# A change to a kernel

A Trainium2 kernel in raw Bass. Each change is traced through the code before it is run; then its result is given, and at the end why.

## The inputs

From the reference program:

~~~python
kernel_name = 'mk_xattn_seq_d2_seqx_r8_0c1eec'
~~~

The reference program's inputs, by name, type and shape:

~~~text
x: float32 [4, 256, 256]
ctx_2048: float32 [4, 1601, 256]
mask_Bx1xSxS2_ff0: float32 [4, 1, 256, 1601]
L0_xattn_Wq: float32 [256, 256]
L0_xattn_bq: float32 [256]
L0_xattn_Wk: float32 [256, 64]
L0_xattn_bk: float32 [64]
L0_xattn_Wv: float32 [256, 64]
L0_xattn_bv: float32 [64]
L0_xattn_Wo: float32 [256, 256]
L0_xattn_bo: float32 [256]
L0_xattn_gamma: float32 [256]
L0_xattn_beta: float32 [256]
L1_xattn_ln1_w: float32 [256]
L1_xattn_ln1_b: float32 [256]
L1_xattn_ln2_w: float32 [256]
L1_xattn_ln2_b: float32 [256]
L1_xattn_maa_x: float32 [256]
L1_xattn_maa_w: float32 [256]
L1_xattn_maa_k: float32 [256]
L1_xattn_maa_v: float32 [256]
L1_xattn_maa_r: float32 [256]
L1_xattn_maa_g: float32 [256]
L1_xattn_maa_w1: float32 [256, 160]
L1_xattn_maa_w2: float32 [5, 32, 256]
L1_xattn_time_decay: float32 [256]
L1_xattn_decay_w1: float32 [256, 64]
L1_xattn_decay_w2: float32 [64, 256]
L1_xattn_faaaa: float32 [32, 8, 1]
L1_xattn_Wr: float32 [256, 256]
L1_xattn_Wk: float32 [256, 256]
L1_xattn_Wv: float32 [256, 256]
L1_xattn_Wg: float32 [256, 256]
L1_xattn_Wo: float32 [256, 256]
L1_xattn_gn_w: float32 [256]
L1_xattn_gn_b: float32 [256]
L1_xattn_fmaa_k: float32 [256]
L1_xattn_fmaa_r: float32 [256]
L1_xattn_fWk: float32 [256, 256]
L1_xattn_fWr: float32 [256, 256]
L1_xattn_fWv: float32 [256, 256]
~~~

## The kernel

This version passes the check below. Parts that the changes do not touch are left out, as marked.

~~~python
from contextlib import ExitStack
import concourse.bass as bass
from concourse import mybir
ALU = mybir.AluOpType
ACT = mybir.ActivationFunctionType
AX = mybir.AxisListType
F32 = mybir.dt.float32
BF16 = mybir.dt.bfloat16
I32 = mybir.dt.int32
P = 128
B, L, C = 4, 256, 256
S = 1601
NH, KVH, HD = 32, 8, 8
GROUPS = NH // KVH
LT = L // P
CT = C // P
ST = -(-S // P)
SLAST = S - (ST - 1) * P
UNITS = KVH // 2
UH = 2 * GROUPS
SPLIT = 64
TERMS = 6
BANK = 512
SCALE = HD ** -0.5
NEG = -3.0e38
EPS0, EPS1 = 1e-6, 1e-5
Q_PART = (0, 0, 1, 1, 0, 2)
K_PART = (0, 1, 0, 1, 2, 0)
# ... lines 29 to 35 stand in the diff
E_PER_UNIT = E_PER_TILE * ST
E_PER_BATCH = E_PER_UNIT * UNITS
CTX_ROUNDS, KV_ROUNDS = -(-ST // 2), -(-ST // 4)
PREP = ([("ctxT", n, "act") for n in range(CTX_ROUNDS)] + [("xT", 0, "act"), ("q", 0, "dve")]
        + [("kv", n, "dve") for n in range(KV_ROUNDS)])
for _u in range(UNITS):
    PREP += [("qT", _u, "act"), ("kT", 2 * _u, "act"), ("kT", 2 * _u + 1, "dve")]
PREP_ACT = sum(r[2] == "act" for r in PREP)
PREP_DVE = len(PREP) - PREP_ACT
BEFORE_UNITS = len(PREP) - 3 * UNITS
def emptied(n):
    return sum(r[2] == "act" for r in PREP[:n]), sum(r[2] == "dve" for r in PREP[:n])
def count(batch, per_batch, n):
    reg, more = batch
    return more * per_batch + n if reg is None else reg * per_batch + (more * per_batch + n)
MIXES, DM, DD = 5, 32, 64
TURNED = ("Wk", "Wv", "Wr", "Wg", "Wo", "fWk", "fWr", "fWv")
VECTORS = ("ln1_w", "ln1_b", "ln2_w", "ln2_b", "maa_x", "maa_w", "maa_k", "maa_v", "maa_r", "maa_g",
           "time_decay", "faaaa", "gn_w", "gn_b", "fmaa_k", "fmaa_r")
LEAD, TURN = 4, 2
UNIT_LENGTH = 32
EXP_AT, VALUES_AT = (0.05, 0.1, 0.35, 0.55), 0.35
AHEAD = LEAD + 2
def order():
    tile = UNIT_LENGTH / ST
    items = []
    def add(at, *item):
        items.append((at, item))
    for g in range(UNITS + 2):
        for n in range(A_PER_UNIT):
            add(UNIT_LENGTH * g + n * UNIT_LENGTH / A_PER_UNIT, "max", g // UNITS, g % UNITS, n)
        if g <= UNITS:
            add(UNIT_LENGTH * (g + 1) + TURN - 0.9, "turn", g // UNITS, g % UNITS, 0)
    start, end = UNIT_LENGTH + AHEAD, UNIT_LENGTH * (UNITS + 1) + AHEAD
    for u in range(UNITS):
        after = UNIT_LENGTH * (u + 1) + LEAD
        for t in range(ST):
            for j in range(E_PER_TILE):
                add(after + tile * (t + EXP_AT[j]) + 0.1, "exp", 0, u, (t, j))
            if t:
                add(after + tile * (t + VALUES_AT), "values", 0, u, t - 1)
        add(after + UNIT_LENGTH + 0.05, "values", 0, u, ST - 1)
        add(after + UNIT_LENGTH + 0.06, "copy", 0, u, 0)
        add(after + UNIT_LENGTH + (2 * tile if u < UNITS - 1 else 1.5), "normal", 0, u, 0)
    def turned(at, batch, u):
        for k in range(3):
            add(at + 2 * k + 0.5, "prep", batch, 0, BEFORE_UNITS + 3 * u + k)
        add(at + 5.5, "v_copy", batch, u, 0)
    turned(start + 1, 0, UNITS - 1)
    at = start + 14
# ... lines 86 to 98 left out
    after = UNIT_LENGTH * UNITS
    for lt in range(LT):
# ... lines 101 to 131 left out
def build(nc, a, out):
    with ExitStack() as whole:
        def sb(name, shape, dt):
            return whole.enter_context(nc.sbuf_tensor(name, shape, dt))
        def sem(name):
            return whole.enter_context(nc.semaphore(name))
        held = {
# ... lines 139 to 151 left out
            "s0": sb("s0", [P, CT, B, HD], F32),
# ... lines 153 to 158 left out
def load_second_part(eng, held, loads_in, a):
# ... lines 160 to 173 left out
    for b in range(B):
        pairs.append((held["state_nat"][2 * b:2 * b + 2, :], a["ctx"][b, 0:2, :]))
        pairs.append((held["s0"][:, :, b, :],
# ... lines 177 to 183 left out
    for shape in ([HD, NH // 2, HD],
                  [HD, NH // 2, HD],
                  [NH // 2, HD],
                  [NH // 2, HD],
                  [1]):
        size = 1
        for n in shape:
            size *= n
        view = place[:, at:at + size]
        if len(shape) == 3:
            view = view.rearrange("p (t h s) -> p t h s", t=shape[0], h=shape[1])
        elif len(shape) == 2:
            view = view.rearrange("p (h s) -> p h s", h=shape[0])
        selectors.append(view)
        at += size
    return selectors
def attention(nc, sem, held, loads_in, a):
    x, ctx_in, mask, Wq, bq, Wk, bk, Wv, bv = (a[n] for n in ("x", "ctx", "mask", "Wq", "bq", "Wk0", "bk", "Wv0", "bv"))
    ident_f, o_nat = held["ident_f"], held["o_nat"]
    with ExitStack() as here:
        def sb(name, shape, dt):
            return here.enter_context(nc.sbuf_tensor(name, shape, dt))
        def psum(name, shape, dt):
            return here.enter_context(nc.psum_tensor(name, shape, dt))
        ident_b = sb("ident_b", [P, P], BF16)
        wq = sb("wq", [P, CT, C], F32)
        wkv = sb("wkv", [P, CT, 2 * KVH * HD], F32)
        bq_row = sb("bq_row", [P, C], F32)
        bkv_row = sb("bkv_row", [P, 2 * KVH * HD], F32)
        ones_col = sb("ones_col", [P, 1], F32)
        x_bat = sb("x_bat", [P, LT, C], F32)
        ctx_nat = held["ctx_nat"]
        ctx_t = sb("ctx_t", [P, CT, ST * P], F32)
        mask_max = sb("mask_max", [P, LT, S], F32)
        mask_exp = sb("mask_exp", [P, LT, S], F32)
        mask_abs = sb("mask_abs", [P, S], BF16)
        mask_sum = sb("mask_sum", [P, LT], F32)
        mask_any = sb("mask_any", [P, LT], F32)
        mask_flag = sb("mask_flag", [1, 1], I32)
        x_t = sb("x_t", [P, CT, L], F32)
        q_f = sb("q_f", [P, LT * C], F32)
        q_rest = sb("q_rest", [P, LT * C], F32)
        q_aug = sb("q_aug", [P, LT, NH, SPLIT], BF16)
        k_f = sb("k_f", [P, ST, KVH * HD], F32)
        k_rest = sb("k_rest", [P, ST * KVH * HD], F32)
        k_aug = sb("k_aug", [P, ST, KVH, SPLIT], BF16)
        v_f = sb("v_f", [P, ST, KVH * HD], F32)
        v_aug = sb("v_aug", [P, ST, KVH, 32], F32)
        q_t = sb("q_t", [P, UNITS, 2, GROUPS, L], BF16)
        k_t = sb("k_t", [P, UNITS, ST * P], BF16)
        max_part = sb("max_part", [P, LT, 2, GROUPS, CHUNKS_PER_ROW], F32)
        zeros = sb("zeros", [P, LT, 2, GROUPS], F32)
        neg_max = sb("neg_max", [P, LT, 2, GROUPS], F32)
        max_rest = sb("max_rest", [P, 2, LT, 2, GROUPS], F32)
        max_split = sb("max_split", [P, LT, 2, 3, GROUPS], BF16)
        max_t = sb("max_t", [24, L], BF16)
        probs = sb("probs", [P, 2, E_PER_TILE, BANK], F32)
# ... lines 241 to 247 stand in the diff
            return (ST * u + t) % 2
        def block_of(aug, term):
            return aug.rearrange("p t h c -> p (t h) c")[:, :, term * HD:(term + 1) * HD]
        def operand(what, i, src):
            src_b = src.bitcast(BF16)
            if what == "qT":
                return [(q_t[SPLIT * half:SPLIT * (half + 1), i, half].rearrange("p h l -> p (h l)"),
                         src_b[SPLIT * half:SPLIT * (half + 1), :]) for half in range(2)]
# ... lines 256 to 262 stand in the diff
        mask_exp_loaded = sem("mask_exp_loaded")
        v_copied = sem("v_copied")
        const_ready = sem("const_ready")
        bias_in = sem("bias_in")
        prep_full = sem("prep_full")
        prep_act = sem("prep_act")
        prep_dve = sem("prep_dve")
        operands_clear = sem("operands_clear")
        q_split = sem("q_split")
        k_split = sem("k_split")
        q_copied = sem("q_copied")
        k_copied = sem("k_copied")
        mask_summed = [sem(f"mask_summed{lt}") for lt in range(LT)]
        mask_counted = sem("mask_counted")
        mask_anyed = sem("mask_anyed")
        mask_flagged = sem("mask_flagged")
        max_full = sem("max_full")
        max_seen = sem("max_seen")
        flag_seen = sem("flag_seen")
        max_done = sem("max_done")
        max_ready = sem("max_ready")
        max_turned = sem("max_turned")
        max_copied = sem("max_copied")
        max_placed = sem("max_placed")
        sc_full = sem("sc_full")
        exp_done = sem("exp_done")
        pv_done = sem("pv_done")
        pv_copied = sem("pv_copied")
        o_turned = sem("o_turned")
        o_summed = sem("o_summed")
        bias_scaled = sem("bias_scaled")
        o_done = sem("o_done")
        o_free = sem("o_free")
        pool_step = sem("pool_step")
        selector_step = sem("selector_step")
        POOL_START, MAX_STEPS = 5, 5
        POOL_PER_BATCH = UNITS * MAX_STEPS
        with nc.Block() as block:
            @block.sync
            def _(sp):
                sp.dma_start(wkv[:, :, 0:KVH * HD], Wk.rearrange("(t p) n -> p t n", p=P)).then_inc(weights_in, 16)
                sp.dma_start(wkv[:, :, KVH * HD:], Wv.rearrange("(t p) n -> p t n", p=P)).then_inc(weights_in, 16)
                sp.dma_start(wq[:], Wq.rearrange("(t p) n -> p t n", p=P)).then_inc(weights_in, 16)
                sp.sem_inc(max_placed, 16)
                def load_context(b):
                    sp.dma_start(x_bat[:], x[b, :, :].rearrange("(t p) c -> p t c", p=P)).then_inc(ctx_loaded, 16)
                    sp.dma_start(ctx_nat[:, 0:ST - 1, :],
                                 ctx_in[b, 0:(ST - 1) * P, :].rearrange("(t p) c -> p t c", p=P)).then_inc(ctx_loaded, 16)
                    sp.dma_start(ctx_nat[0:SLAST, ST - 1, :], ctx_in[b, (ST - 1) * P:S, :]).then_inc(ctx_loaded, 16)
                def load_mask(b, lt):
                    sp.dma_start(mask_max[:, lt, :], mask[b, 0, lt * P:(lt + 1) * P, :]).then_inc(mask_loaded[lt], 16)
                def load_mask_exp(b):
                    sp.dma_start(mask_exp[:], mask[b, 0, :, :].rearrange("(t p) s -> p t s", p=P)).then_inc(mask_exp_loaded, 16)
                def place_maxima(batch, u):
                    sp.wait_ge(max_copied, count(batch, UNITS, u + 1))
                    for half in range(2):
                        row = SPLIT * half + TERMS * HD
                        sp.dma_start(q_t[row:row + 3, u, half, :, :], max_t[12 * half:12 * half + 12, :]).then_inc(max_placed, 16)
# ... lines 321 to 326 left out
                with sp.Fori(0, B - 1) as b:
                    sp.wait_ge(prep_act, b * PREP_ACT + (CTX_ROUNDS + 1))
                    load_context(b + 1)
                    for u in range(1, UNITS):
                        if u == UNITS - 1:
                            sp.wait_ge(max_done, b * A_PER_BATCH + (A_PER_BATCH - A_PER_UNIT // 2 + MAX_BUFFERS - 1))
# ... lines 333 to 335 left out
                    sp.wait_ge(max_done, b * A_PER_BATCH + (A_PER_BATCH + MAX_BUFFERS - 1))
# ... lines 337 to 340 left out
                    sp.wait_ge(sc_full, b * E_PER_BATCH + E_PER_BATCH)
# ... lines 342 to 415 left out
            def _(pe):
                pe.sem_inc(pv_done, 2)
                pe.sem_inc(o_turned, 1)
                pe.sem_inc(max_turned, 1)
                pe.wait_ge(const_ready, 1)
                pe.wait_ge(weights_in, 48)
                def prep(batch, n, ahead):
# ... lines 423 to 427 left out
                        else:
                            out = ring[n % 4]
# ... lines 430 to 437 left out
                                pe.wait_ge(ctx_loaded, count(batch, 48, 48))
                            for t in range(2 * i, min(2 * i + 2, ST)):
                                r = rows_of(t)
                                for j in range(CT):
                                    at = (2 * (t % 2) + j) * P
                                    mm = pe.transpose(out[:, at:at + r], ctx_nat[0:r, t, j * P:(j + 1) * P], ident_f[0:r, 0:r])
                        elif what == "xT":
                            for lt in range(LT):
                                for j in range(CT):
                                    mm = pe.transpose(out[:, j * L + lt * P:j * L + (lt + 1) * P],
                                                      x_bat[:, lt, j * P:(j + 1) * P], ident_f[:])
                        elif what == "q":
                            pe.wait_ge(prep_act, count(batch, PREP_ACT, CTX_ROUNDS + 1))
                            for lt in range(LT):
                                for j in range(CT):
                                    mm = pe.matmul(out[:, lt * C:(lt + 1) * C], x_t[:, j, lt * P:(lt + 1) * P], wq[:, j, :],
                                                   start=(j == 0), stop=(j == CT - 1))
                        elif what == "kv":
                            for t in range(4 * i, min(4 * i + 4, ST)):
                                r = rows_of(t)
                                for j in range(CT):
                                    mm = pe.matmul(out[0:r, (t % 4) * P:(t % 4 + 1) * P], ctx_t[:, j, t * P:t * P + r],
                                                   wkv[:, j, :], start=(j == 0), stop=(j == CT - 1))
                        elif what == "qT":
                            if i == 0:
                                pe.wait_ge(q_split, count(batch, 5, 5))
                                pe.wait_ge(q_copied, count(batch, 1, 1))
                            for hh in range(GROUPS):
                                for lt in range(LT):
                                    pair = q_aug[:, lt, UH * i + 2 * hh:UH * i + 2 * hh + 2, :].rearrange("p h c -> p (h c)")
                                    at = hh * L + lt * P
                                    mm = pe.transpose(out_b[:, at:at + P], pair, ident_b[:])
                        else:
                            if i == 0:
                                pe.wait_ge(k_split, count(batch, 5, 5))
                                pe.wait_ge(k_copied, count(batch, 1, 1))
                            for t in range(8 * (i % 2), min(8 * (i % 2) + 8, ST)):
                                r = rows_of(t) + rows_of(t) % 2
                                at = (t % 8) * P
                                mm = pe.transpose(out_b[:, at:at + r],
                                                  k_aug[0:r, t, i - i % 2:i - i % 2 + 2, :].rearrange("p h c -> p (h c)"), ident_b[0:r, 0:r])
                        mm.then_inc(prep_full, 1)
                def row_max(batch, u, n, first):
                    row, k = divmod(n, CHUNKS_PER_ROW)
                    lt, half, hh = row // UH, row // GROUPS % 2, row % GROUPS
                    a = A_PER_UNIT * u + n
                    if n == 0:
                        by_act, by_dve = emptied(BEFORE_UNITS + 3 * (u + 1))
                        pe.wait_ge(prep_act, count(batch, PREP_ACT, by_act))
                        pe.wait_ge(prep_dve, count(batch, PREP_DVE, by_dve))
# ... lines 488 to 494 stand in the diff
                                       k_t[:, u, s0:s1], start=True, stop=True)
                    mm.then_inc(max_full, 1)
                def turn_maxima(batch, u):
                    pe.wait_ge(pool_step, count(batch, POOL_PER_BATCH, POOL_START + MAX_STEPS * (u + 1)))
                    side_bank_free()
                    side_user[0] = ("turn", batch, u)
                    for lt in range(LT):
                        mm = pe.transpose(p_side[0:24, :].bitcast(BF16)[:, lt * P:(lt + 1) * P],
                                          max_split[:, lt].rearrange("p a k h -> p (a k h)"), ident_b[:])
                    mm.then_inc(max_turned, 1)
                def scores(batch, u, t, j, masked):
                    e = E_PER_UNIT * u + E_PER_TILE * t + j
                    half, r = j // 2, rows_of(t)
                    heads = slice(2 * (j % 2), 2 * (j % 2) + 2)
                    if t == 0 and j == 0:
# ... lines 510 to 517 stand in the diff
                            for lt in range(LT):
                                at = h * L + lt * P
                                mm = pe.matmul(out[:, at:at + P], mask_exp[:, lt, t * P:t * P + r], ident_f[:],
                                               start=False, stop=(lt == LT - 1 and h == 1))
# ... lines 522 to 528 stand in the diff
                    for j in range(4):
                        mm = pe.matmul(p_pv[32 * j:32 * j + 32, :], v_aug[0:r, t, 2 * u + j // 2, :], probs[0:r, t_buf(u, t), j, :],
                                       start=(t == 0), stop=(t == ST - 1), tile_position=(0, 32 * j))
                    mm.then_inc(pv_done, 1)
                def turn_output(batch, u):
                    pe.wait_ge(pv_copied, count(batch, UNITS, u + 2))
                    side_bank_free()
                    side_user[0] = ("normal", batch, u)
                    for lt in range(LT):
                        for e in range(2):
                            k = 2 * lt + e
                            mm = pe.transpose(p_side[:, k * P:(k + 1) * P], pv_sb[:, e * L + lt * P:e * L + (lt + 1) * P], ident_f[:])
                    mm.then_inc(o_turned, 1)
                def count_mask(batch):
                    pe.wait_ge(mask_anyed, count(batch, 1, 1))
                    side_bank_free()
                    side_user[0] = ("mask_count", batch, 0)
                    for lt in range(LT):
                        mm = pe.matmul(p_side[0:1, 0:1], mask_any[:, lt:lt + 1], ones_col[:], start=(lt == 0), stop=(lt == LT - 1))
                    mm.then_inc(mask_counted, 1)
                side_user = [None]
                def side_bank_free():
                    if side_user[0] is None:
                        return
                    kind, batch, n = side_user[0]
                    if kind == "prep":
                        if PREP[n][2] == "act":
                            pe.wait_ge(prep_act, count(batch, PREP_ACT, emptied(n + 1)[0]))
                        else:
                            pe.wait_ge(prep_dve, count(batch, PREP_DVE, emptied(n + 1)[1]))
                    elif kind == "mask_count":
                        pe.wait_ge(mask_flagged, count(batch, 1, 1))
                    elif kind == "turn":
                        pe.wait_ge(max_copied, count(batch, UNITS, n + 1))
                    elif kind == "normal":
                        pe.wait_ge(o_done, count(batch, UNITS, n + 2))
                    else:
                        pe.wait_ge(max_copied, count(batch, UNITS, 1))
                        pe.wait_ge(o_done, count(batch, UNITS, 1))
                def walk(items, reg, masked, more=0, first=False):
                    side_user[0] = None if first else ("step", (reg, more), 0)
                    for kind, batch, u, n in items:
                        batch = (reg, more + batch)
                        if kind == "max":
                            row_max(batch, u, n, first)
                        elif kind == "exp":
                            scores(batch, u, *n, masked)
                        elif kind == "values":
                            values(batch, u, n)
                        elif kind == "turn":
                            turn_maxima(batch, u)
                        elif kind == "normal":
                            turn_output(batch, u)
                        elif kind == "prep":
                            prep(batch, n, not first or n >= BEFORE_UNITS + 3)
                        elif kind == "mask_count":
                            count_mask(batch)
                def by_mask(items, reg, more=0):
                    pe.wait_ge(mask_flagged, count((reg, more), 1, 1))
                    pe.sem_inc(flag_seen, 1)
                    flag = pe.value_load(mask_flag[0:1, 0:1])
                    with pe.If(flag > 0):
                        walk(items, reg, True, more)
                    with pe.Else():
                        walk(items, reg, False, more)
                walk(FIRST_STEP, None, False, first=True)
                with pe.Fori(0, B - 1) as b:
                    by_mask(STEP, b)
                by_mask(LAST_STEP, None, B - 1)
            @block.scalar
            def _(act):
# ... lines 600 to 606 stand in the diff
                    for term, part in enumerate(parts):
                        first = parts.index(part)
                        if term != first:
                            act.wait_ge(split, count(batch, 5, 2 * part + 1))
                            last = act.activation(block_of(aug, term), block_of(aug, first), ACT.Copy)
                    last.then_inc(copied, 1)
                def prep(batch, n, ahead):
                    what, i, who = PREP[n]
                    if who != "act":
                        return
                    act.wait_ge(prep_full, count(batch, len(PREP), n + 1))
                    src = p_side[:] if ahead else ring[n % 4]
                    if what == "ctxT":
                        tiles = min(2, ST - 2 * i)
                        w = rows_of(2 * i)
                        ins = act.activation(
                            ctx_t[:, :, 2 * i * P:(2 * i + tiles) * P].rearrange("p j (t s) -> p t j s", s=P)[:, :, :, 0:w],
                            src[:, 0:tiles * CT * P].rearrange("p (t j s) -> p t j s", j=CT, s=P)[:, :, :, 0:w], ACT.Copy)
                    elif what == "xT":
                        ins = act.activation(x_t[:].rearrange("p j l -> p (j l)"), src, ACT.Copy)
                    else:
                        for to, of in operand(what, i, src):
                            ins = act.activation(to, of, ACT.Copy)
                    ins.then_inc(prep_act, 1)
                def exponential(batch, u, t, j):
                    r, e = rows_of(t), E_PER_UNIT * u + E_PER_TILE * t + j
# ... lines 633 to 639 stand in the diff
                        if kind == "exp":
                            exponential(batch, u, *n)
                        elif kind == "turn":
                            act.wait_ge(max_turned, count(batch, UNITS, u + 2))
                            act.wait_ge(max_placed, count(batch, 32 * UNITS, 32 * u + 16))
                            act.activation(max_t[:], p_side[0:24, :].bitcast(BF16)[:, 0:L], ACT.Copy).then_inc(max_copied, 1)
                        elif kind == "copy":
                            act.wait_ge(pv_done, count(batch, UNITS * ST, ST * (u + 1) + 2))
                            act.wait_ge(o_turned, count(batch, UNITS, u + 1))
                            act.activation(pv_sb[:], p_pv[:], ACT.Copy).then_inc(pv_copied, 1)
                        elif kind == "prep":
                            prep(batch, n, not first or n >= BEFORE_UNITS + 3)
                        elif kind == "copy_terms":
                            copy_terms(batch, u)
                        elif kind == "mask_sum":
                            act.wait_ge(mask_loaded[u], count(batch, 16, 16))
                            if not (first and u == 0):
                                act.wait_ge(mask_summed[1 - u], count(batch, 1, u))
                            act.activation(mask_abs[:], mask_max[:, u, :], ACT.Abs, accum_out=mask_sum[:, u:u + 1])\
                                .then_inc(mask_summed[u], 1)
                walk(FIRST_STEP, None, first=True)
                with act.Fori(0, B - 1) as b:
                    walk(STEP, b)
                walk(LAST_STEP, None, B - 1)
            @block.vector
            def _(dve):
                dve.sem_inc(max_done, MAX_BUFFERS - 1)
                dve.sem_inc(o_done, 1)
                dve.memset(q_aug[:], 0.0).then_inc(operands_clear, 1)
                dve.memset(k_aug[:], 0.0).then_inc(operands_clear, 1)
                dve.memset(k_f[:], 0.0).then_inc(operands_clear, 1)
                dve.memset(q_t[:], 0.0).then_inc(operands_clear, 1)
                dve.wait_ge(operands_clear, 4)
                dve.memset(k_aug[:, :, :, TERMS * HD:TERMS * HD + 3], 1.0).then_inc(operands_clear, 1)
                dve.wait_ge(const_ready, 1)
                dve.wait_ge(operands_clear, 5)
                dve.wait_ge(bias_in, 48)
                dve.tensor_scalar(bq_row[:], bq_row[:], SCALE, None, ALU.mult).then_inc(bias_scaled, 1)
                dve.wait_ge(bias_scaled, 1)
                def split(batch, which, step):
                    full, rest, aug, parts, done = (
                        (q_f[:], q_rest, q_aug[:], Q_PART, q_split),
                        (k_f[:].rearrange("p t n -> p (t n)"), k_rest, k_aug[:], K_PART, k_split))[which]
                    def left(k):
                        value = full if k == 0 else rest[:]
                        return value.rearrange("p (h d) -> p h d", d=HD)
                    k = step // 2
                    part = block_of(aug, parts.index(k))
                    if step:
                        dve.wait_ge(done, count(batch, 5, step))
                    else:
                        dve.wait_ge(prep_dve, count(batch, PREP_DVE, 1 + KV_ROUNDS if which else 1))
                    if step % 2 == 0:
                        dve.tensor_copy(part, left(k)).then_inc(done, 1)
                    else:
                        dve.tensor_tensor(left(k + 1), left(k), part, ALU.subtract).then_inc(done, 1)
                def prep(batch, n, ahead):
                    what, i, who = PREP[n]
                    if who != "dve":
                        return
                    dve.wait_ge(prep_full, count(batch, len(PREP), n + 1))
                    src = p_side[:] if ahead else ring[n % 4]
                    if what == "q":
                        for lt in range(LT):
                            for half in range(2):
                                def cols(ap, order):
                                    return ap.rearrange(order, u=UNITS, half=2, h=GROUPS)
                                ins = dve.scalar_tensor_tensor(
                                    out=cols(q_f[:, lt * C:(lt + 1) * C], "p (u h half d) -> p u h half d")[:, :, :, half, :],
                                    in0=cols(src[:, lt * C:(lt + 1) * C], "p (u half h d) -> p u half h d")[:, :, half, :, :],
                                    scalar=SCALE, in1=cols(bq_row[:], "p (u half h d) -> p u half h d")[:, :, half, :, :],
                                    op0=ALU.mult, op1=ALU.add)
                    elif what == "kT":
                        for to, of in operand(what, i, src):
                            ins = dve.tensor_copy(to, of)
                    else:
                        if i == 0 and ahead:
                            dve.wait_ge(v_copied, count(batch, UNITS, 0))
                        tiles, r, w = min(4, ST - 4 * i), rows_of(4 * i), KVH * HD
                        both = src[0:r, 0:tiles * P].rearrange("p (t n) -> p t n", n=P)
                        bias = bkv_row[0:r, :].unsqueeze(1).to_broadcast([r, tiles, P])
                        dve.tensor_tensor(k_f[0:r, 4 * i:4 * i + tiles, :], both[:, :, 0:w], bias[:, :, 0:w], ALU.add)
                        ins = dve.tensor_tensor(v_f[0:r, 4 * i:4 * i + tiles, :], both[:, :, w:], bias[:, :, w:], ALU.add)
                    ins.then_inc(prep_dve, 1)
                def row_max(batch, u, n, first):
                    row, k = divmod(n, CHUNKS_PER_ROW)
                    lt, half, hh = row // UH, row // GROUPS % 2, row % GROUPS
                    lo, hi = CHUNK_EDGES[k], CHUNK_EDGES[k + 1]
                    if u == 0 and n in (0, A_PER_UNIT // 2):
                        dve.wait_ge(mask_loaded[lt], count(batch, 16, 16))
                    if n == 0 and not (first and u == 0):
                        dve.wait_ge(max_ready, count(batch, UNITS, u))
                    dve.wait_ge(max_full, count(batch, A_PER_BATCH, A_PER_UNIT * u + n + 1))
                    dve.sem_inc(max_seen, 1)
                    sc = p_max[:, n % MAX_BUFFERS].rearrange("p a n -> p (a n)")[:, 0:hi - lo]
                    dve.tensor_tensor_reduce(sc, sc, mask_max[:, lt, lo:hi], 1.0, NEG, ALU.add, ALU.max,
                                             max_part[:, lt, half, hh, k:k + 1]).then_inc(max_done, 1)
                    if n == A_PER_UNIT - 1:
                        dve.wait_ge(max_done, count(batch, A_PER_BATCH, A_PER_UNIT * (u + 1) + MAX_BUFFERS - 1))
                        dve.wait_ge(pool_step, count(batch, POOL_PER_BATCH, POOL_START + MAX_STEPS * u))
                        dve.tensor_reduce(neg_max[:], max_part[:], AX.X, ALU.max, negate=True).then_inc(max_ready, 1)
                def normal(batch, u):
                    dve.wait_ge(o_turned, count(batch, UNITS, u + 2))
                    turned = p_side[:].rearrange("p (t e j c) -> p t e j c", t=LT, e=2, j=4)
                    dve.reciprocal(row_sum[:].rearrange("p t e j -> p (t e) j"),
                                   p_side[:].rearrange("p (k j c) -> p k j c", k=4, j=4)[:, :, :, HD]).then_inc(o_summed, 1)
                    dve.wait_ge(o_summed, count(batch, UNITS, u + 1))
                    reg, more = batch
                    for lt in range(LT):
                        ins = dve.tensor_tensor(
                            o_nat[:, more if reg is None else reg, lt, UH * HD * u:UH * HD * (u + 1)].rearrange("p (j e d) -> p e j d", e=2, d=HD),
                            turned[:, lt, :, :, 0:HD],
                            row_sum[:, lt].unsqueeze(3).to_broadcast([P, 2, 4, HD]), ALU.mult)
                    ins.then_inc(o_done, 1)
                def walk(items, reg, more=0, first=False):
                    for kind, batch, u, n in items:
                        batch = (reg, more + batch)
                        if kind == "max":
                            row_max(batch, u, n, first)
                        elif kind == "normal":
                            normal(batch, u)
                        elif kind == "prep":
                            prep(batch, n, not first or n >= BEFORE_UNITS + 3)
                        elif kind == "split":
                            split(batch, u, n)
                        elif kind == "mask_any":
                            for lt in range(LT):
                                dve.wait_ge(mask_summed[lt], count(batch, 1, 1))
                            dve.tensor_scalar(mask_any[:], mask_sum[:], 0.0, None, ALU.is_gt).then_inc(mask_anyed, 1)
                        elif kind == "mask_flag":
                            dve.wait_ge(mask_counted, count(batch, 1, 1))
                            dve.tensor_scalar(mask_flag[:], p_side[0:1, 0:1], 0.5, None, ALU.is_gt).then_inc(mask_flagged, 1)
                walk(FIRST_STEP, None, first=True)
                with dve.Fori(0, B - 1) as b:
                    walk(STEP, b)
                walk(LAST_STEP, None, B - 1)
PAIRS = B // 2
CHUNKS = CT * B
ROUNDS_OF = {"turn_w": (1, "act"), "turn_vec": (1, "act"), "turn_o": (2, "act"), "out0": (2, "dve"), "turn_x": (2, "dve"),
             "mix": (2, "act"), "dec1": (1, "act"), "dec2": (2, "act"), "own": (2, "dve"), "spread": (4, "dve"), "sum": (1, "dve"),
             "mean": (2, "dve"), "var": (1, "act"), "inverse": (2, "dve"), "out1": (2, "dve"), "turn_c": (2, "dve"), "fk": (2, "act"), "fr": (2, "act"),
             "fv": (2, "dve")}
ROUNDS_OF.update({f"m{f}": (2, "dve") for f in range(MIXES)})
ROUNDS_OF.update({f"p{f}": (2, "act") for f in range(1, MIXES)})
def merged(one, other):
    at = [((k + 0.5) / len(stages), stage) for stages in (one, other) for k, stage in enumerate(stages)]
    return [stage for _, stage in sorted(at, key=lambda x: x[0])]
def stage_order():
# ... lines 788 to 812 left out
def mixing(nc, sem, held, loads_in, out):
    with ExitStack() as here:
        def sb(name, shape, dt=F32):
            return here.enter_context(nc.sbuf_tensor(name, shape, dt))
# ... lines 817 to 839 left out
        bank = [here.enter_context(nc.psum_tensor(f"bank{n}", [P, BANK], F32)) for n in range(8)]
# ... lines 841 to 881 left out
        def half(ps):
# ... lines 883 to 885 left out
        def bank_of(name, n):
            return bank[ROUNDS.index((name, n)) % 8]
# ... lines 888 to 893 left out
        with nc.Block() as block:
            @block.gpsimd
            def _(pool):
# ... lines 897 to 918 left out
                def first_state(n):
# ... lines 920 to 922 left out
                    pool.tensor_scalar(states[n % 2][:, :, 0], held["s0"][:, j, b, :], 1.0, None, ALU.mult).then_inc(s0_placed, 1)
# ... lines 924 to 935 left out
            def _(pe):
                at = [0]
                def next_bank(name, n):
# ... lines 939 to 944 left out
                    return bank[here % 8]
# ... lines 946 to 958 left out
                def channels_out(name, n, source, weight):
                    nb, jo = place(n)
                    out = next_bank(name, n)
                    for j in range(CT):
                        mm = pe.matmul(half(out), weight[:, j, jo * P:(jo + 1) * P], two(source[:, j], nb),
# ... lines 964 to 989 left out
                def mix(g):
                    pe.wait_ge(xxx_ready, CT * (g + 1))
                    for n in rounds("mix", g):
                        nb, last = n // 2, n % 2
                        out = next_bank("mix", n)
                        lo, hi = ((MIXES - 1) * DM, MIXES * DM) if last else (0, (MIXES - 1) * DM)
                        for j in range(CT):
                            mm = pe.matmul(half(out[0:hi - lo, :]), held["maa_w1"][:, j, lo:hi], two(xxx[:, j], nb), start=(j == 0), stop=(j == CT - 1))
                        mm.then_inc(full["mix"], 1)
                def mixed_by(f, g):
                    for n in rounds(f"m{f}", g):
# ... lines 1001 to 1008 left out
                        pe.matmul(out[:], w[:, j * P:(j + 1) * P], t[:, nb * BANK:(nb + 1) * BANK], start=True, stop=True)\
# ... lines 1010 to 1015 left out
                def dec1(g):
                    pe.wait_ge(mixed_ready[0], 2 * g + 2)
                    out = next_bank("dec1", g)
                    for j in range(CT):
                        mm = pe.matmul(half(out[0:DD, :]), held["decay_w1"][:, j, :], two(mixed[0][:, j], g), start=(j == 0), stop=(j == CT - 1))
                    mm.then_inc(full["dec1"], 1)
                def dec2(g):
                    pe.wait_ge(done["dec1"], g + 1)
                    for n in rounds("dec2", g):
                        nb, j = place(n)
                        out = next_bank("dec2", n)
                        pe.matmul(out[:], held["decay_w2"][:, j * P:(j + 1) * P], dec[0:DD, nb * BANK:(nb + 1) * BANK], start=True, stop=True)\
                            .then_inc(full["dec2"], 1)
                def own(g):
                    for n in rounds("own", g):
# ... lines 1031 to 1033 left out
                        pe.matmul(half(out), heads[:].rearrange("p h s -> p (h s)"), two(mixed[2][:, j], nb), start=True, stop=True)\
# ... lines 1035 to 1050 left out
                def head_mean(g):
                    pe.wait_ge(done["sum"], CHUNKS // PAIRS * (g + 1))
                    for n in rounds("mean", g):
                        nb, j = place(n)
                        out = next_bank("mean", n)
                        pe.matmul(half(out), eighth.rearrange("p h s -> p (h s)"), two(xxx[:, j], nb), start=True, stop=True)\
# ... lines 1057 to 1066 left out
                def inverse(g):
                    for n in rounds("inverse", g):
                        nb, j = place(n)
                        pe.wait_ge(widened, n + 1)
                        out = half(next_bank("inverse", n))
# ... lines 1072 to 1105 left out
            def _(act):
# ... lines 1107 to 1113 left out
                def turn_vec(_):
# ... lines 1115 to 1119 left out
                    lo, hi = CT * VECTORS.index("gn_w"), CT * VECTORS.index("gn_b") + CT
                    act.activation(cols[:, lo:hi], cols[:, lo:hi], ACT.Copy, scale=0.5).then_inc(gn_halved, 1)
# ... lines 1122 to 1124 left out
                def mix(g):
                    act.wait_ge(full["turn_w"], len(TURNED))
                    for n, ps in each("mix", g):
                        nb, last = n // 2, n % 2
                        to = (lo_last[0:DM] if last else lo_rank)[:, nb * BANK:(nb + 1) * BANK]
                        act.activation(to, ps[0:DM, :] if last else ps[:], ACT.Tanh).then_inc(done["mix"], 1)
                def dec1(g):
                    for n, ps in each("dec1", g):
                        act.activation(dec[0:DD, n * BANK:(n + 1) * BANK], ps[0:DD, :], ACT.Tanh).then_inc(done["dec1"], 1)
                def dec2(g):
                    for n, ps in each("dec2", g):
                        nb, j = place(n)
                        act.activation(two(w_all[:, j], nb), half(ps), ACT.Exp, bias=col("time_decay", j)).then_inc(done["dec2"], 1)
                    for n in rounds("dec2", g):
# ... lines 1139 to 1141 left out
                        act.activation(w, w, ACT.Exp, scale=-1.0).then_inc(w_ready, 1)
                def projected(f, g):
                    to = {1: k_all, 2: v_all, 3: r_all, 4: g_all}[f]
                    for n, ps in each(f"p{f}", g):
                        nb, j = place(n)
                        ins = act.activation(two(to[:, j], nb), half(ps), ACT.Copy)
                        if f == 4:
                            ins = act.activation(two(xxx[:, j], nb), half(ps), ACT.Tanh, scale=0.5)
# ... lines 1150 to 1173 left out
                def fk(g):
                    for n, ps in each("fk", g):
                        nb, j = place(n)
                        act.activation(two(k_all[:, j], nb), half(ps), ACT.Relu).then_inc(done["fk"], 1)
# ... lines 1178 to 1189 left out
            def _(dve):
# ... lines 1191 to 1259 left out
                def mix(f, g):
# ... lines 1261 to 1263 left out
                    for n, ps in each(f"m{f}", g):
                        nb, j = place(n)
                        dve.scalar_tensor_tensor(out=two(mixed[f % 3][:, j], nb), in0=half(ps), scalar=col("maa_" + "wkvrg"[f], j),
                                                 in1=two(sx[:, j], nb), op0=ALU.add, op1=ALU.mult).then_inc(done[f"m{f}"], 1)
                def own(g):
# ... lines 1269 to 1275 left out
                    for n, ps in each("own", g):
                        nb, j = place(n)
                        dve.tensor_tensor(two(sx[:, j], nb), half(ps), two(v_all[:, j], nb), ALU.mult).then_inc(done["own"], 1)
# ... lines 1279 to 1283 left out
                def recur(n):
# ... lines 1285 to 1291 left out
                    for i, ps in each("spread", n):
                        t = 2 * (i - 4 * n)
                        dve.tensor_tensor(kv_in[:, t:t + 2, :], half(ps),
# ... lines 1295 to 1305 left out
                def mean(g):
                    dve.wait_ge(done["sum"], CHUNKS // PAIRS * (g + 1))
                    for n, ps in each("mean", g):
                        nb, j = place(n)
                        dve.tensor_tensor(two(k_all[:, j], nb), two(xxx[:, j], nb), half(ps), ALU.subtract).then_inc(done["mean"], 1)
# ... lines 1311 to 1314 left out
                def inverse(g):
                    dve.wait_ge(gn_halved, 1)
                    for n, ps in each("inverse", g):
                        nb, j = place(n)
                        d = two(k_all[:, j], nb)
                        dve.tensor_tensor(d, d, half(ps), ALU.mult).then_inc(done["inverse"], 1)
# ... lines 1321 to 1368 left out
~~~

## The check

Each version is built for the chip and then run in the instruction-level simulator with its race detector on. The run must end, and the outputs must be finite and agree with the reference within bounds. A version can fail by a data race, a semaphore race, a deadlock, NaN or inf, wrong values, a read of memory that it has not written, or a refusal by the build. The simulator fills memory that was never written with NaN and refuses most reads of bytes that still belong to an earlier tile. The race detector takes semaphore waits and drains, with what follows from them, as order. Queue order serves between TensorE's matmuls and transposes, except in the row-tile case below; on another engine it does not order a compute instruction's write after an earlier compute instruction's read, whatever the distance. It also counts as data races, when nothing orders them, two engines on one PSUM bank and 32-partition quadrant, reads included; two matmuls from different row tiles of one tiling mode into one bank and quadrant; and two Pool instructions in which different Q7 cores both read or both write the same 16 partitions, the cores being counted from each operand's start partition. A wait on an engine's compute instruction covers its earlier compute instructions. Most reads of SBUF or PSUM bytes last written under another tensor's name are refused, padding included.

## Change 1, to the kernel above

~~~diff
--- before.py
+++ after.py
@@ -29,7 +29,7 @@
 CHUNK_EDGES = (0, 401, 801, 1201, S)
 CHUNKS_PER_ROW = len(CHUNK_EDGES) - 1
 CHUNK_BANKS = -(-max(hi - lo for lo, hi in zip(CHUNK_EDGES, CHUNK_EDGES[1:])) // BANK)
-MAX_BUFFERS = 4 // CHUNK_BANKS
+MAX_BUFFERS, SCORE_BUFFERS = 3, 3
 A_PER_UNIT = UH * LT * CHUNKS_PER_ROW
 A_PER_BATCH = A_PER_UNIT * UNITS
 E_PER_TILE = 4
@@ -241,7 +241,7 @@
         pv_sb = sb("pv_sb", [P, BANK], F32)
         row_sum = sb("row_sum", [P, LT, 2, 4], F32)
         p_max = psum("p_max", [P, MAX_BUFFERS, CHUNK_BANKS, BANK], F32)
-        p_sc = psum("p_sc", [P, 2, BANK], F32)
+        p_sc = psum("p_sc", [P, SCORE_BUFFERS, BANK], F32)
         p_pv = psum("p_pv", [P, BANK], F32)
         p_side = psum("p_side", [P, BANK], F32)
         def t_buf(u, t):
@@ -256,7 +256,7 @@
             lo = 8 * (i % 2) * P
             hi = min(lo + 8 * P, S)
             return [(k_t[:, i // 2, lo:hi], src_b[:, 0:hi - lo])]
-        ring = [p_max[:, k // CHUNK_BANKS, k % CHUNK_BANKS, :] for k in range(4)]
+        ring = [*(p_max[:, k, 0, :] for k in range(MAX_BUFFERS)), *(p_sc[:, k, :] for k in range(4 - MAX_BUFFERS))]
         weights_in = sem("weights_in")
         ctx_loaded = sem("ctx_loaded")
         mask_loaded = [sem(f"mask_loaded{lt}") for lt in range(LT)]
@@ -488,7 +488,7 @@
                     if first and u == 0 and n < MAX_BUFFERS:
                         pe.wait_ge(prep_act, emptied(BEFORE_UNITS + 3)[0])
                     else:
-                        pe.wait_ge(max_done, count(batch, A_PER_BATCH, a))
+                        pe.wait_ge(max_done, count(batch, A_PER_BATCH, max(a, MAX_BUFFERS - 1)))
                     for bank, s0 in enumerate(range(CHUNK_EDGES[k], CHUNK_EDGES[k + 1], BANK)):
                         s1 = min(s0 + BANK, CHUNK_EDGES[k + 1])
                         mm = pe.matmul(p_max[:, n % MAX_BUFFERS, bank, 0:s1 - s0], q_t[:, u, half, hh, lt * P:(lt + 1) * P],
@@ -510,8 +510,8 @@
                         pe.wait_ge(max_placed, count(batch, 32 * UNITS, 32 * (u + 1) + 16))
                         if masked and u == 0:
                             pe.wait_ge(mask_exp_loaded, count(batch, 16, 16))
-                    pe.wait_ge(exp_done, count(batch, E_PER_BATCH, e + 1))
-                    out = p_sc[0:r, e % 2, :]
+                    pe.wait_ge(exp_done, count(batch, E_PER_BATCH, max(e + 1, SCORE_BUFFERS)))
+                    out = p_sc[0:r, e % SCORE_BUFFERS, :]
                     mm = pe.matmul(out, k_t[:, u, t * P:t * P + r], q_t[:, u, half, heads, :], start=True, stop=not masked)
                     if masked:
                         for h in range(2):
@@ -522,7 +522,7 @@
                     mm.then_inc(sc_full, 1)
                 def values(batch, u, t):
                     r = rows_of(t)
-                    pe.wait_ge(exp_done, count(batch, E_PER_BATCH, E_PER_UNIT * u + E_PER_TILE * (t + 1) + 2))
+                    pe.wait_ge(exp_done, count(batch, E_PER_BATCH, E_PER_UNIT * u + E_PER_TILE * (t + 1) + SCORE_BUFFERS))
                     if t == 0:
                         pe.wait_ge(v_copied, count(batch, UNITS, u + 1))
                         pe.wait_ge(pv_copied, count(batch, UNITS, u + 1))
@@ -600,7 +600,7 @@
                 act.dma_start(bq_row[:], bq.partition_broadcast(P)).then_inc(bias_in, 16)
                 act.dma_start(bkv_row[:, 0:KVH * HD], bk.partition_broadcast(P)).then_inc(bias_in, 16)
                 act.dma_start(bkv_row[:, KVH * HD:], bv.partition_broadcast(P)).then_inc(bias_in, 16)
-                act.sem_inc(exp_done, 2)
+                act.sem_inc(exp_done, SCORE_BUFFERS)
                 act.sem_inc(pv_copied, 1)
                 def copy_terms(batch, which):
                     aug, parts, split, copied = ((q_aug[:], Q_PART, q_split, q_copied), (k_aug[:], K_PART, k_split, k_copied))[which]
@@ -633,7 +633,7 @@
                     act.wait_ge(sc_full, count(batch, E_PER_BATCH, e + 1))
                     if j == 0:
                         act.wait_ge(pv_done, count(batch, UNITS * ST, ST * u + t + 1))
-                    act.activation(probs[0:r, t_buf(u, t), j, :], p_sc[0:r, e % 2, :], ACT.Exp).then_inc(exp_done, 1)
+                    act.activation(probs[0:r, t_buf(u, t), j, :], p_sc[0:r, e % SCORE_BUFFERS, :], ACT.Exp).then_inc(exp_done, 1)
                 def walk(items, reg, more=0, first=False):
                     for kind, batch, u, n in items:
                         batch = (reg, more + batch)
~~~

### Trace

1. The hunks in order.
 - Constants: `MAX_BUFFERS, SCORE_BUFFERS = 3, 3`, where `MAX_BUFFERS` was `4 // CHUNK_BANKS`.
 - PSUM tensors: `p_max` takes its depth from `MAX_BUFFERS`, and `p_sc` goes from 2 to `SCORE_BUFFERS` banks.
 - `ring`: four prep banks, now drawn from `p_max` and `p_sc`.
 - PE `row_max`: the wait on `max_done` becomes `max(a, MAX_BUFFERS - 1)`; the bank is still `n % MAX_BUFFERS`.
 - PE `scores`: wait `max(e + 1, SCORE_BUFFERS)`, bank `e % SCORE_BUFFERS`.
 - PE `values`: offset `+ SCORE_BUFFERS`.
 - ACT: `exp_done` is preset to `SCORE_BUFFERS`.
 - ACT `exponential`: reads `p_sc[0:r, e % SCORE_BUFFERS, :]`.

2. Sizes. The chunk edges 0, 401, 801, 1201, 1601 give lengths 401, 400, 400, 400, so `CHUNK_BANKS` is 1 and the old `MAX_BUFFERS` was 4. PSUM before: 4 + 2 + 1 (`p_pv`) + 1 (`p_side`) = 8 banks. After: 3 + 3 + 1 + 1 = 8. The Trainium skill's PSUM page gives 8 banks of 2 KiB per partition, so this fits exactly. `A_PER_UNIT` = 8 * 2 * 4 = 64, `A_PER_BATCH` = 256, `E_PER_UNIT` = 4 * 13 = 52, `E_PER_BATCH` = 208.

3. The ring. `ring` has three `p_max` banks plus `p_sc` bank 0, four entries as `ring[n % 4]` needs. Can a prep round still sit in `p_sc` bank 0 when the first score is written there? `BEFORE_UNITS` = 7 + 1 + 1 + 4 = 13, and rounds below 16 use the ring in the first step. At `n == 0`, PE waits for `prep_act` and `prep_dve` up to `emptied(BEFORE_UNITS + 3*(u+1))`, which for u = 0 covers all sixteen. The first row maximum (time 0) precedes the first score (time 36 or later) on PE. That wait closes it.

4. Scores. `exp_done` starts at 3. For batch 0, e = 0, 1, 2 wait for 3 and pass at once into banks 0, 1, 2. e = 3 waits for 4, so exponential 0 is done and bank 0 is free. At a unit boundary, `e = E_PER_UNIT * u + ...` runs on: e = 52 uses bank 1, whose last user is e = 49; the wait for 53 means 50 exponentials are done, 0 to 49. Good. For e = 207: bank 0, wait 208, 205 done, 0 to 204, and bank 0's earlier user is 204.

5. Batch boundary for scores. 208 % 3 = 1, so the next batch's e = 0 uses bank 0, last used by e = 207. Its wait is 208 + 3, meaning all 208 exponentials have completed. e = 1 and e = 2 wait for the same value, and e = 3 for 208 + 4, its own batch's e = 0. The `max` is what makes the bank sequence restart safely, and no score waits for an exponential whose score comes later, so no cycle arises here.

6. `values` waits for `52u + 4(t+1) + 3`; less the preset 3 this is all exponentials through tile t. The reader's index in `exponential` matches the writer's. This part closes.

7. Row maxima inside a unit. DVE presets `max_done` to `MAX_BUFFERS - 1` = 2. A wait for `a` therefore means a - 2 maxima done, numbers 0 to a - 3. For u = 0, n = 3: a = 3, maximum 0 done, bank 0 free. For n = 31: bank 1, last user 28, and the wait for 31 covers 0 to 28. The interior is right.

8. Batch boundary for maxima. In batch b at u = 0, n = 0, the wait is 256b + 2, so all 256b earlier maxima are done; n = 1 and n = 2 have the same wait. Safe.

9. Unit boundary for maxima. Is the bank sequence continuous from unit to unit as the score sequence is? The bank is `n % MAX_BUFFERS`, and n restarts at 0 every unit. 64 % 3 = 1, so n = 63 uses bank 0 and the next unit's n = 0 also uses bank 0. With four buffers 64 % 4 = 0 and the sequence was continuous. Now for u = 1, n = 0: a = 64, `max(64, 2)` = 64, so 62 maxima are done, 0 to 61. Maximum 63, which reads bank 0 and also writes it in place (`dve.tensor_tensor_reduce(sc, sc, ...)`), need not have run. The PE matmul for a = 64 writes that same bank on all 128 partitions. The neighbours are sound: n = 1 goes to bank 1, last user n = 61, wait 65 covers 0 to 62; n = 2 goes to bank 2, last user n = 62, wait 66 covers 0 to 63. Exactly one matmul at each boundary lacks its order.

10. Does another wait order it? At n = 0 PE also waits for prep counts. For unit 3 the preps are placed by `turned(start + 1, 0, UNITS - 1)` with start = 38, that is at 39.5, 41.5 and 43.5. Unit 2's n = 63 stands at 64 + 31.5 = 95.5 and unit 3's n = 0 at 96. The DVE prep thus precedes maximum 63 on its queue by a long way, and its count says nothing about 63. The `turn` for unit 2, which waits for `pool_step` and hence for `max_ready`, stands at 96 + 32 * 0 + 1.1 = 97.1, after n = 0.

11. Other PE items near 95.5 to 96 are scores and values of unit 1. They wait on `exp_done`. ACT's exponentials wait on `sc_full` and `pv_done`, and ACT's `turn` for unit 2 comes after 97. The output turn of unit 0 is near 73 and unit 1's is past 100; the DVE `normal` it may wait for is not behind maximum 63. Some item placements are left out, but the printed unit 3 case needs no unseen line: its prep is already fixed, and a prep or mask item that waited on DVE past maximum 63 would have to fall within that half-unit gap.

12. Consequences. PE may issue matmul 64 as soon as maximum 61 is done, while DVE still has 62 and 63 to do. The PSUM page says that a TensorE write and a VectorE access in one bank and quadrant at once raise a collision; the hardware does not arbitrate. The detector would see a PE write and a DVE read/write on the same bytes without order. Values could also go wrong, but the unordered access comes first.

13. Deadlock check. PE at a = 64 waits only for maxima whose matmuls are already issued, so nothing stops. The SP waits with `+ MAX_BUFFERS - 1` scale with the new preset. No new semaphore sharing appears.

14. Weighing. The score buffers, the ring and the batch boundaries close. The unit boundary of `p_max` does not: bank 0 is reused back to back with a wait two maxima short. The forecast is a data race on PSUM between the matmul of n = 0 in a later unit and the reduction of n = 63 before it.

Verdict before the run: it fails with a data race (chance of passing: 4 in 100).

### Result

The version failed with a data race.

~~~text
PsumBankConflict: PSUM bank conflict (core 0): DVE READ(p_max) and the earlier PE WRITE(p_max) both use PSUM bank 0, partitions 0-31, and nothing orders them: the earlier instruction is PE instruction #190 and engine DVE is only synchronized with PE instructions through #189.
Prior Instruction I-720 :  PE Matmult wait:S[max_done]>=64 out=[dt.float32@p_max_set:[[1536, 128], [1, 401]]] in=[dt.bfloat16@k_t_set+1664:[[6656, 128], [1, 401]], dt.bfloat16@q_t_set+2048:[[8192, 128], [1, 128]]] start_tensor_calc=True stop_tensor_calc=True tile_size=(128, 128) tile_position=(0, 0)  update:S[max_full]++1
Current Instruction I-11531 : DVE TENSOR_TENSOR_REDUCE_ADD_MAX out=[dt.float32@p_max_set:[[1536, 128], [1, 400]], dt.float32@max_part_set+63:[[64, 128], [1, 1]]] in=[dt.float32@p_max_set:[[1536, 128], [1, 400]], dt.float32@mask_max_set+2802:[[3202, 128], [1, 400]], -300000000000000000000000000000000000000, 1] isa_opcode=174 verify=True op_name=TENSOR_TENSOR_REDUCE_ADD_MAX rd1_en=True subdim=0 shape=CustomDveShape.TTSS imm2=0.0 row=1 perf_max=0 stateful=False 
~~~

## Trying a fix

Step 9 found this fault. The 401-column matmul waiting for `max_done` 64 is unit 1's n = 0, writing bank 0. The DVE reduction into `max_part` offset 63 is unit 0's n = 63 there. Both sides need the batch-wide number modulo three.

~~~diff
--- before.py
+++ after.py
@@ -492,5 +492,5 @@
                     for bank, s0 in enumerate(range(CHUNK_EDGES[k], CHUNK_EDGES[k + 1], BANK)):
                         s1 = min(s0 + BANK, CHUNK_EDGES[k + 1])
-                        mm = pe.matmul(p_max[:, n % MAX_BUFFERS, bank, 0:s1 - s0], q_t[:, u, half, hh, lt * P:(lt + 1) * P],
+                        mm = pe.matmul(p_max[:, a % MAX_BUFFERS, bank, 0:s1 - s0], q_t[:, u, half, hh, lt * P:(lt + 1) * P],
                                        k_t[:, u, s0:s1], start=True, stop=True)
                     mm.then_inc(max_full, 1)
@@ -732,5 +732,5 @@
                     dve.wait_ge(max_full, count(batch, A_PER_BATCH, A_PER_UNIT * u + n + 1))
                     dve.sem_inc(max_seen, 1)
-                    sc = p_max[:, n % MAX_BUFFERS].rearrange("p a n -> p (a n)")[:, 0:hi - lo]
+                    sc = p_max[:, (A_PER_UNIT * u + n) % MAX_BUFFERS].rearrange("p a n -> p (a n)")[:, 0:hi - lo]
                     dve.tensor_tensor_reduce(sc, sc, mask_max[:, lt, lo:hi], 1.0, NEG, ALU.add, ALU.max,
                                              max_part[:, lt, half, hh, k:k + 1]).then_inc(max_done, 1)
~~~

Number 64 now takes bank 1, last used by 61, and its wait for 64 covers 0 to 61. Each later number is likewise three after its bank's last user. At a batch boundary, 255 and the next 0 share bank 0, but the `max` makes numbers 0, 1 and 2 wait for the whole earlier batch. PSUM space and counts stay the same. The remaining risk is a second fault in left-out ring or SP lines, which looks small. Chance of passing: 93 in 100.

The patched version passed the check.

The pass shows no unordered pair left on the `p_max` banks in the paths that this run took; it was not run on a chip. The patch cures the fault and adds no wait. It gives up nothing of the change: three maxima banks and three score banks stay. The two index lines were tested together and belong together, as the PE write and the DVE read must name one bank. By the printed lines the index is not the only place to mend: with `n` kept in it, a wait at n = 0 of a later unit for two more maxima, `a + 2`, would order the pair as well, at the price of holding that matmul until maximum 63 is done. That form was not run.

## Why change 1 failed

A wait written for a running count covers a rotating bank's last user while the bank index follows the same count; where the index restarts out of phase, the wait there must reach further. Here the wait runs on `a`, but the index ran on `n`, which restarts each unit. With four buffers, 64 % 4 = 0 kept the two in phase. The rule follows from the code. The Trainium skill's PSUM page gives the hazard: unarbitrated access by two engines to one bank and quadrant. A chip would be exposed to that collision or to lost scores (not run).

The trace in hindsight. The forecast of the trace was right, and step 9 decided it. The result settles step 10's question for the boundary at a = 64: no other wait orders the pair. Step 2's bank total holds, and so does step 6's finding on the scores. Step 11 leaned partly on left-out placements. The patched version's pass agrees with steps 3 to 6 and 8.

To carry over. When a buffer count changes, check that the length after which an index restarts is still a multiple of the new count; if it is not, as with 64 % 3, a wait written for a running count no longer covers the bank's last user, unless it is made to reach further at the restart. At the batch boundary 256 % 3 is 1 as well, and there `max(a, MAX_BUFFERS - 1)` does this.
